# A change to a kernel

A Trainium2 kernel in raw Bass. Each change is traced through the code before it is run; then its result is given, and at the end why.

## The kernel

This version passes the check below. Parts that the changes do not touch are left out, as marked.

~~~python
from contextlib import ExitStack
from typing import Any, NamedTuple
import numpy as np
import concourse.bass as bass
from concourse import mybir
F32 = mybir.dt.float32
F16 = mybir.dt.float16
F32R = mybir.dt.float32r
BF16 = mybir.dt.bfloat16
I16 = mybir.dt.int16
I32 = mybir.dt.int32
ACT = mybir.ActivationFunctionType
ALU = mybir.AluOpType
AX_X = mybir.AxisListType.X
P = 128
BANK = 512
SLOTS = 4
UNROLL = 4
LN_EPS, RMS_EPS = 1e-5, 1e-6
QK_SCALE = 1.0 / 128.0
QK_LIFT = 32.0
GELU_C0 = float(np.sqrt(2.0 / np.pi))
GELU_C1 = GELU_C0 * 0.044715
ACT_FRAC, W_FRAC = 16.0, 64.0
Q_MIN, Q_MAX = -128.0, 127.0
ROTARY_BASE = 2500
W_PEAK = 2.0 ** -15
W_FLOOR = 1e-33
TURN = (1, 0, 2, 3)
V_DROP = 16.0
EXPONENT = 0x7F800000
class Batch(NamedTuple):
    off: int
    def plus(self, d):
        return Batch(self.off + d)
    def inside(self, total):
        return 0 <= self.off < total
    def has(self, d):
        return self.off >= d
    @property
    def at(self):
        return slice(self.off, self.off + 1)
def done(j):
    return j.off + 1
def landed_once(j):
    return 16 * (j.off + 1)
def landed(j):
    return 16 * (j.off // SLOTS) + 16
def is_first(j):
    return j.off == 0
def decoder_layer(nc, x, ctx_rows, ctx_cols, wq, wk, wv, wo, w1_cols, b1, w2_cols, b2, tables, out):
    B, T, M = x.shape
    S = ctx_rows.shape[1]
    _, H, D = wq.shape
    HD = H * D
    F = b1.shape[0]
    MC = M // P
    FC = F // P
    SC = 3
    SP = S // SC
    HH = H // 2
    HALF = D // 2
    VW = D + 1
    OH = BANK // VW
    assert S == SC * SP and D == P and HH * T <= BANK and SP <= P and B % SLOTS == 0 and T % 16 == 0
    with ExitStack() as stack:
        def sb(name, shape, dt=F32):
            return stack.enter_context(nc.sbuf_tensor(name, shape, dt))
        def sem(name):
            return stack.enter_context(nc.semaphore(name))
# ... lines 71 to 130 left out
        xn2 = sb("xn2", [T, M])
# ... lines 132 to 147 left out
        psum = stack.enter_context(nc.psum_tensor("psum", [P, 8, BANK], F32))
# ... lines 149 to 175 left out
        y1_added, y2_added, y_ready, x2_done, x2_stats_done, x2_rstd_done = map(sem, ("y1_added", "y2_added", "y_ready", "x2_done", "x2_stats_done", "x2_rstd_done"))
        xn2_done, xn2T_ready, xn2T_copied, h_ready, h_squared, h_u_done = map(sem, ("xn2_done", "xn2T_ready", "xn2T_copied", "h_ready", "h_squared", "h_u_done"))
        tanh_done, g_done, ctxout_ready, x3_done, x3_stats_done, x3_rstd_done = map(sem, ("tanh_done", "g_done", "ctxout_ready", "x3_done", "x3_stats_done", "x3_rstd_done"))
        x3b_done, xq_int_done, xq_done, f0_ready, f1_ready, f0_int_done = map(sem, ("x3b_done", "xq_int_done", "xq_done", "f0_ready", "f1_ready", "f0_int_done"))
        f1_int_done, f0_q_done, f1_q_done, f2_ready, out_done, q_squared = map(sem, ("f1_int_done", "f0_q_done", "f1_q_done", "f2_ready", "out_done", "q_squared"))
# ... lines 181 to 201 left out
            def load_weights():
                sp.wait_ge(w_lo_done, 3 * MC)
                sp.dma_start(w1_raw, w1_cols).then_inc(w1_in, 16)
                sp.dma_start(w2_raw, w2_cols).then_inc(w2_in, 16)
            def load_ctxT(j):
                sp.dma_start(ctxT[:, j.off % 2], ctx_cols[j.at].rearrange("o (c p) s -> (o p) c s", p=P)).then_inc(
                    ctxT_landed[j.off % SLOTS], 16)
            def transpose_xq(j):
                sp.wait_ge(xq_done, done(j))
                sp.dma_start_transpose(xqT[:, :, :], xq[:, :]).then_inc(xqT_landed, 16)
            def load_x(j):
                if j.off < 2:
                    return
                if j.has(4):
                    sp.wait_ge(x2_done, done(j.plus(-4)))
                sp.dma_start(x_in[:, j.off % SLOTS, :], x[j.at].rearrange("o t m -> (o t) m")).then_inc(x_landed[j.off % SLOTS], 16)
            def transpose_k(j):
                sp.wait_ge(k_lo_done, done(j))
                sp.dma_start_transpose(qkT[:, 1], qk16[:, 1].rearrange("t l n -> t (l n)")).then_inc(kT_landed, 16)
            def store_out(j):
                if j.off >= B - 2:
                    sp.wait_ge(out_done, done(j))
                sp.dma_start(out[j.at].rearrange("o t m -> (o t) m"), y_out[:, j.off % SLOTS, :]).then_inc(out_stored[j.off % SLOTS], 16)
            def transpose_q(j):
                sp.wait_ge(q_lo_done, done(j))
                sp.dma_start_transpose(qkT[:, 0], qk16[:, 0].rearrange("t l n -> t (l n)")).then_inc(qT_landed, 16)
            def transpose_o(j):
                sp.wait_ge(o_lo_done, done(j))
                sp.dma_start_transpose(oT16[:, :, :], o16[:, :, :].rearrange("t l n -> t (l n)")).then_inc(oT_landed, 16)
            def load_ctx(j):
                sp.dma_start(ctx_in[:, j.off % 2], ctx_rows[j.at].rearrange("o (p c) m -> (o p) c m", c=SC)).then_inc(
                    ctx_landed[j.off % SLOTS], 16)
            def transpose_x(j):
                sp.wait_ge(xn_lo_done, done(j))
                if j.has(1):
                    sp.wait_ge(v1_ready, done(j.plus(-1)))
                sp.dma_start_transpose(xT16[:, :, :], xn16[:, :, :].rearrange("t l n -> t (l n)")).then_inc(xT_landed, 16)
            def body(i):
                a, c, d, e, g, i = (Batch(i + 3), Batch(i + 1), Batch(i - 0), Batch(i - 1), Batch(i - 3), Batch(i - 5))
                if e.inside(B):
                    load_ctxT(e)
                if g.inside(B):
                    transpose_xq(g)
                if a.inside(B):
                    load_x(a)
                if c.inside(B):
                    if c.off == 0:
                        load_weights()
                    transpose_k(c)
                if i.inside(B):
                    store_out(i)
                if c.inside(B):
                    transpose_q(c)
                if d.inside(B):
                    transpose_o(d)
                if e.inside(B):
                    load_ctx(e)
                if a.inside(B):
                    transpose_x(a)
# ... lines 261 to 273 left out
            def carry_wait():
                pool.tensor_tensor(pool_cell[:, :], pool_cell[:, :], pool_cell[:, :], ALU.mult)
            def root_weights():
                for n in TURN:
                    pool.wait_ge(w_sq_done, TURN.index(n) + 1)
                    pool.tensor_tensor(w_root[:, n:n + 1], w_sq[:, n:n + 1], nhalf[:, 0:1], ALU.pow).then_inc(w_root_done, 1)
            def variance_x(j):
                pool.wait_ge(x_stats_done, done(j))
                pool.tensor_tensor(ve[0][:, :], mv[0][:, 1:2], ln_eps[:, :], ALU.add).then_inc(x_var_done, 1)
            def add_b2(j):
                if j.has(1):
                    pool.wait_ge(out_done, done(j.plus(-1)))
                pool.tensor_tensor(x3b[:, :], x3[:, :], b2_rows[:, :], ALU.add).then_inc(x3b_done, 1)
            def root_x(j):
                pool.wait_ge(x_var_done, done(j))
                pool.tensor_tensor(rstd[0][:, :], ve[0][:, :], nhalf[0:T, 0:1], ALU.pow).then_inc(x_rstd_done, 1)
            def turn_k(j):
                pool.wait_ge(k_sin_done, done(j))
                pool.tensor_tensor(turn_c[:, 1, :], turn_c[:, 1, :], turn_s[:, 1, :], ALU.add).then_inc(k_turned, 1)
            def rms_root_k(j):
                pool.wait_ge(k_summed, done(j))
                if is_first(j):
                    pool.wait_ge(eps_done, TURN.index(1) + 1)
                pool.tensor_tensor(ms[:, 1, :], ss[:, 1, :], rms_eps[:, 1, :], ALU.add).then_inc(k_ms_done, 1)
                pool.wait_ge(k_ms_done, done(j))
                pool.tensor_tensor(rms[:, 1, :], ms[:, 1, :], nhalf[0:T, 0:H], ALU.pow).then_inc(k_rms_done, 1)
            def mask_later_keys(j):
                pool.wait_ge(exp_done, done(j))
                carry_wait()
                p = p_sb.rearrange("k (h t) -> k h t", h=H)
                pool.affine_select(out=p, in_=p, compare_op=ALU.is_ge, fill=0.0, base=0,
                                   pattern=[[0, H], [1, T]], channel_multiplier=-1).then_inc(p_done, 1)
            def root_x3(j):
                pool.wait_ge(x3_stats_done, done(j))
                pool.tensor_tensor(rstd[2][:, :], ve[2][:, :], nhalf[0:T, 0:1], ALU.pow).then_inc(x3_rstd_done, 1)
            def rms_root_q(j):
                pool.wait_ge(q_summed, done(j))
                if is_first(j):
                    pool.wait_ge(eps_done, TURN.index(0) + 1)
                pool.tensor_tensor(ms[:, 0, :], ss[:, 0, :], rms_eps[:, 0, :], ALU.add).then_inc(q_ms_done, 1)
                pool.wait_ge(q_ms_done, done(j))
                pool.tensor_tensor(rms[:, 0, :], ms[:, 0, :], nhalf[0:T, 0:H], ALU.pow).then_inc(q_rms_done, 1)
            def root_x2(j):
                pool.wait_ge(x2_stats_done, done(j))
                pool.tensor_tensor(ve[1][:, :], mv[1][:, 1:2], ln_eps[:, :], ALU.add).then_inc(x2_var_done, 1)
                pool.wait_ge(x2_var_done, done(j))
                pool.tensor_tensor(rstd[1][:, :], ve[1][:, :], nhalf[0:T, 0:1], ALU.pow).then_inc(x2_rstd_done, 1)
            def body(i):
                a, b, c, d, f, g = (Batch(i + 3), Batch(i + 2), Batch(i + 1), Batch(i - 0), Batch(i - 2), Batch(i - 3))
                if a.inside(B):
                    variance_x(a)
                if g.inside(B):
                    add_b2(g)
                if a.inside(B):
                    root_x(a)
                    if a.off == 0:
                        root_weights()
                if b.inside(B):
                    turn_k(b)
                    rms_root_k(b)
                if c.inside(B):
                    mask_later_keys(c)
                if f.inside(B):
                    root_x3(f)
                if b.inside(B):
                    rms_root_q(b)
                if d.inside(B):
                    root_x2(d)
# ... lines 342 to 344 left out
        def _(dve):
            def fixed(out_, in_):
                return dve.tensor_scalar(out_, in_, Q_MAX, Q_MIN, ALU.min, ALU.max)
            def heads(ap):
                return ap.rearrange("t (h d) -> t h d", h=H)
            def turn_cos(w, ps):
                return dve.tensor_tensor(turn_c[:, w, :].rearrange("t (b h d) -> t b h d", b=2, d=D),
                                         ps.rearrange("t b (h d) -> t b h d", d=D),
                                         cos_t[:, :].unsqueeze(1).unsqueeze(1).broadcast_to([T, 2, HH, D]), ALU.mult)
            def turn_sin(w, ps):
                halves = ps.rearrange("t b (h two f) -> t (b h) two f", two=2, f=HALF)[:, :, ::-1, :]
                table = sin_t[:, :].rearrange("t (two f) -> t two f", two=2).unsqueeze(1).broadcast_to([T, H, 2, HALF])
                return dve.tensor_tensor(turn_s[:, w, :].rearrange("t (h two f) -> t h two f", two=2, f=HALF), halves, table, ALU.mult)
            def bound_weights(n):
                dve.wait_ge(w_summed, TURN.index(n) + 1)
                dve.tensor_scalar(w_sq[:, n:n + 1], w_sum_ps[:, n:n + 1], W_FLOOR, None, ALU.max).then_inc(w_sq_done, 1)
            def lift_weights(n):
                dve.wait_ge(w_root_done, TURN.index(n) + 1)
                dve.tensor_scalar(w_lift[:, n:n + 1].bitcast(I32), w_root[:, n:n + 1].bitcast(I32), EXPONENT, None,
                                  ALU.bitwise_and).then_inc(w_lift_done, 1)
                dve.wait_ge(w_lift_done, TURN.index(n) + 1)
                lift = w_lift[0:T, n:n + 1]
                if n < 2:
                    if n == TURN[0]:
                        dve.wait_ge(const_done, 6)
                    dve.tensor_scalar(rms_eps[:, n, :], eps_0[:, :], lift, lift, ALU.mult, ALU.mult).then_inc(eps_done, 1)
            def split_projection(n):
                for c in range(MC):
                    dve.wait_ge(w_hi_done, TURN.index(n) * MC + c + 1)
                    dve.scalar_tensor_tensor(out=wqkv[:, 1, c, n, :], in0=w_raw[:, c, n, :], scalar=w_lift[:, n:n + 1],
                                             in1=wqkv[:, 0, c, n, :], op0=ALU.mult, op1=ALU.subtract).then_inc(w_lo_done, 1)
            def split_wo():
                dve.wait_ge(wo_done, 1)
                dve.scalar_tensor_tensor(out=wo16[:, 1, :, :], in0=wo_raw[:, :, :], scalar=w_lift[:, 3:4], in1=wo16[:, 0, :, :],
                                         op0=ALU.mult, op1=ALU.subtract).then_inc(wo_done, 1)
                dve.tensor_scalar(o_unit[:, :], w_lift[0:T, 2:3], w_lift[0:T, 3:4], 1.0 / V_DROP,
                                  ALU.mult, ALU.mult).then_inc(o_unit_done, 1)
                dve.wait_ge(o_unit_done, 1)
                dve.reciprocal(y_unit[:, :], o_unit[:, :]).then_inc(y_unit_done, 1)
            def prepare_projections():
                one, two, three = TURN[0:3]
                bound_weights(one)
                bound_weights(two)
                lift_weights(one)
                lift_weights(two)
                split_projection(one)
                bound_weights(three)
                lift_weights(three)
                split_projection(two)
                split_projection(three)
                dve.wait_ge(table_in, 32)
            def prepare_wo():
                bound_weights(3)
                lift_weights(3)
                split_wo()
            def clip_weights(n):
                dve.wait_ge(w_int_done, n + 1)
                dst = (w1T[:, :, :, :].rearrange("p m c f -> p (m c f)"), w2T[:, :, :].rearrange("p c m -> p (c m)"))[n]
                fixed(dst, (w1_int[:, :], w2_int[:, :])[n]).then_inc(w_q_done, 1)
            def fixed_biases():
                dve.wait_ge(b_in, 32)
                dve.tensor_scalar(b1_int[:, :], b1_raw[:, :], W_FRAC, None, ALU.mult).then_inc(b_int_done, 1)
                dve.tensor_scalar(b2_int[:, :], b2_raw[:, :], W_FRAC, None, ALU.mult).then_inc(b_int_done, 1)
                dve.wait_ge(b_int_done, 2)
                fixed(b1_clip[:, :], b1_int[:, :]).then_inc(b_clip_done, 1)
                fixed(b2_clip[:, :], b2_int[:, :]).then_inc(b_clip_done, 1)
                dve.wait_ge(b_clip_done, 2)
                dve.tensor_scalar(b1_col[:, :], b1_clip[:, :], ACT_FRAC / W_FRAC, None, ALU.mult).then_inc(b_done, 1)
                dve.tensor_scalar(b2_rows[:, :], b2_clip[:, :], 1.0 / W_FRAC, None, ALU.mult).then_inc(b_done, 1)
            def invert_sums(j):
                dve.wait_ge(o_ready, done(j))
                full = H // OH
                rest = H - full * OH
                for ps, hs, nb in ((o_ps[:, 0:full, :], slice(0, full * OH), full),
                                   (o_ps[:, full:full + 1, 0:rest * VW], slice(full * OH, H), 1)):
                    last = dve.reciprocal(rden[:, hs].rearrange("t (b h) -> t b h", b=nb).unsqueeze(3),
                                          ps.rearrange("t b (h e) -> t b h e", e=VW)[:, :, :, D:VW])
                last.then_inc(rden_done, 1)
            def stats_x2(j):
                dve.wait_ge(x2_done, done(j))
                dve.bn_stats(stat[1][:, :], x2[:, j.off % 2, :]).then_inc(x2_bn_done, 1)
                dve.wait_ge(x2_bn_done, done(j))
                dve.memset(wait_cell[:, 1:2], 0.0)
                dve.bn_aggr(mv[1][:, :], stat[1][:, :]).then_inc(x2_stats_done, 1)
            def split_q(j):
                dve.wait_ge(q_hi1_done, done(j))
                for h in range(H):
                    at = slice(h * D, (h + 1) * D)
                    last = dve.scalar_tensor_tensor(out=qk16[:, 0, 1, at], in0=turn_c[:, 0, at], scalar=rms[:, 0, h:h + 1],
                                                    in1=qk16[:, 0, 0, at], op0=ALU.mult, op1=ALU.subtract)
                last.then_inc(q_lo_done, 1)
            def normalise_x2(j):
                dve.wait_ge(x2_rstd_done, done(j))
                dve.tensor_scalar(xn2[:, :], x2[:, j.off % 2, :], mv[1][:, 0:1], rstd[1][:, 0:1], ALU.subtract, ALU.mult).then_inc(xn2_done, 1)
            def stats_x(j):
                dve.wait_ge(x_landed[j.off % SLOTS], landed(j))
                dve.bn_stats(stat[0][:, :], x_in[:, j.off % SLOTS, :]).then_inc(x_bn_done, 1)
                dve.wait_ge(x_bn_done, done(j))
                dve.memset(wait_cell[:, 0:1], 0.0)
                dve.bn_aggr(mv[0][:, :], stat[0][:, :]).then_inc(x_stats_done, 1)
            def residual_out(j):
                dve.wait_ge(f2_ready, done(j))
                if j.has(4):
                    dve.wait_ge(out_stored[(j.plus(-4)).off % SLOTS], landed(j.plus(-4)))
                if j.off == B - 1:
                    dve.wait_ge(x3b_done, done(j))
                dve.scalar_tensor_tensor(out=y_out[:, j.off % SLOTS, :], in0=f2_ps, scalar=1.0 / (ACT_FRAC * W_FRAC),
                                         in1=x3b[:, :], op0=ALU.mult, op1=ALU.add).then_inc(out_done, 1)
            def split_o(j):
                dve.wait_ge(o_hi_done, done(j))
                dve.tensor_tensor(o16[:, 1, :], on[:, :], o16[:, 0, :], ALU.subtract).then_inc(o_lo_done, 1)
            def turn_cos_k(j):
                dve.wait_ge(k_squared, done(j))
                turn_cos(1, k_ps).then_inc(k_cos_done, 1)
            def turn_sin_k(j):
                turn_sin(1, k_ps).then_inc(k_sin_done, 1)
            def residual_ctx(j):
                dve.wait_ge(ctxout_ready, done(j))
                if j.has(1):
                    dve.wait_ge(x3b_done, done(j.plus(-1)))
                dve.scalar_tensor_tensor(out=x3[:, :], in0=ctx_ps, scalar=0.5, in1=x2[:, j.off % 2, :], op0=ALU.mult, op1=ALU.add).then_inc(x3_done, 1)
            def sum_squares_k(j):
                dve.tensor_reduce(ss[:, 1, :], heads(sq[:, 1, :]), AX_X, ALU.add).then_inc(k_summed, 1)
            def turn_cos_q(j):
                dve.wait_ge(q_squared, done(j))
                if 1 <= j.off <= 4:
                    dve.wait_ge(q_lo_done, done(j.plus(-1)))
                turn_cos(0, q_ps).then_inc(q_cos_done, 1)
            def normalise_x(j):
                dve.wait_ge(x_rstd_done, done(j))
                dve.tensor_scalar(xn1[:, :], x_in[:, j.off % SLOTS, :], mv[0][:, 0:1], rstd[0][:, 0:1],
                                  ALU.subtract, ALU.mult).then_inc(xn_done, 1)
            def stats_x3(j):
                dve.wait_ge(x3_done, done(j))
                dve.bn_stats(stat[2][:, :], x3[:, :]).then_inc(x3_bn_done, 1)
                dve.wait_ge(x3_bn_done, done(j))
                dve.memset(wait_cell[:, 2:3], 0.0)
                dve.bn_aggr(mv[2][:, :], stat[2][:, :]).then_inc(x3_mv_done, 1)
                dve.wait_ge(x3_mv_done, done(j))
                dve.tensor_scalar(ve[2][:, :], mv[2][:, 1:2], LN_EPS, 1.0 / ACT_FRAC ** 2, ALU.add, ALU.mult).then_inc(x3_stats_done, 1)
            def gelu_inner(j):
                dve.wait_ge(h_squared, done(j))
                dve.scalar_tensor_tensor(out=h_t[:, :], in0=h_sq[:, :], scalar=GELU_C0, in1=h_ps, op0=ALU.add, op1=ALU.mult).then_inc(h_u_done, 1)
            def clip_hidden1(j):
                if j.off >= B - 2:
                    dve.wait_ge(f1_int_done, done(j))
                dve.tensor_scalar(f_q[:, 1 * FC // 2:2 * FC // 2, :].rearrange("p c t -> p (c t)"),
                                  f_int[:, 1 * FC // 2 * T:2 * FC // 2 * T], Q_MAX, None, ALU.min).then_inc(f1_q_done, 1)
            def split_xn(j):
                dve.wait_ge(xn_hi_done, done(j))
                dve.tensor_tensor(xn16[:, 1, :], xn1[:, :], xn16[:, 0, :], ALU.subtract).then_inc(xn_lo_done, 1)
            def sum_squares_q(j):
                dve.tensor_reduce(ss[:, 0, :], heads(sq[:, 0, :]), AX_X, ALU.add).then_inc(q_summed, 1)
            def turn_sin_q(j):
                turn_sin(0, q_ps).then_inc(q_sin_done, 1)
            def quantise_x3(j):
                dve.wait_ge(x3_rstd_done, done(j))
                dve.tensor_scalar(xq_int[:, :], x3[:, :], mv[2][:, 0:1], rstd[2][:, 0:1], ALU.subtract, ALU.mult).then_inc(xq_int_done, 1)
            def turn_q(j):
                dve.wait_ge(q_sin_done, done(j))
                dve.tensor_tensor(turn_c[:, 0, :], turn_c[:, 0, :], turn_s[:, 0, :], ALU.add).then_inc(q_turned, 1)
            def clip_hidden0(j):
                if j.off >= B - 4:
                    dve.wait_ge(f0_int_done, done(j))
                dve.tensor_scalar(f_q[:, 0 * FC // 2:1 * FC // 2, :].rearrange("p c t -> p (c t)"),
                                  f_int[:, 0 * FC // 2 * T:1 * FC // 2 * T], Q_MAX, None, ALU.min).then_inc(f0_q_done, 1)
            def clip_x3(j):
                dve.wait_ge(xq_int_done, done(j))
                fixed(xq[:, :], xq_int[:, :]).then_inc(xq_done, 1)
            def gelu_outer(j):
                dve.wait_ge(tanh_done, done(j))
                dve.scalar_tensor_tensor(out=g[:, :], in0=h_t[:, :], scalar=1.0, in1=h_ps, op0=ALU.add, op1=ALU.mult).then_inc(g_done, 1)
            def residual_attention(j):
                dve.wait_ge(y0_added, done(j))
                if is_first(j):
                    dve.wait_ge(y_unit_done, 1)
                dve.scalar_tensor_tensor(out=x2[:, j.off % 2, :], in0=y_ps, scalar=y_unit[:, 0:1], in1=x_in[:, j.off % SLOTS, :],
                                         op0=ALU.mult, op1=ALU.add).then_inc(x2_done, 1)
            def split_k(j):
                dve.wait_ge(k_hi0_done, done(j))
                dve.tensor_tensor(qk16[:, 1, 1, :], kn[:, :], qk16[:, 1, 0, :], ALU.subtract).then_inc(k_lo_done, 1)
            def body(i):
                b, c, d, e, f, g, h, i = (Batch(i + 2), Batch(i + 1), Batch(i - 0), Batch(i - 1), Batch(i - 2), Batch(i - 3), Batch(i - 4), Batch(i - 5))
                if e.inside(B):
                    invert_sums(e)
                if f.inside(B):
                    stats_x2(f)
                if d.inside(B):
                    split_q(d)
                    if d.off == 0:
                        clip_weights(0)
                        clip_weights(1)
                        fixed_biases()
                if f.inside(B):
                    normalise_x2(f)
                if b.inside(B):
                    stats_x(b)
                if i.inside(B):
                    residual_out(i)
                if e.inside(B):
                    split_o(e)
                if c.inside(B):
                    if c.off == 0:
                        prepare_wo()
                    turn_cos_k(c)
                    turn_sin_k(c)
                if g.inside(B):
                    residual_ctx(g)
                if c.inside(B):
                    sum_squares_k(c)
                    turn_cos_q(c)
                if b.inside(B):
                    normalise_x(b)
                if g.inside(B):
                    stats_x3(g)
                if f.inside(B):
                    gelu_inner(f)
                if h.inside(B):
                    clip_hidden1(h)
                if b.inside(B):
                    split_xn(b)
                    if b.off == 0:
                        prepare_projections()
                if c.inside(B):
                    sum_squares_q(c)
                    turn_sin_q(c)
                if g.inside(B):
                    quantise_x3(g)
                if c.inside(B):
                    turn_q(c)
                if h.inside(B):
                    clip_hidden0(h)
                if g.inside(B):
                    clip_x3(g)
                if f.inside(B):
                    gelu_outer(f)
                if e.inside(B):
                    residual_attention(e)
                if c.inside(B):
                    split_k(c)
            for i in range(-3, B + 5):
                body(i)
        @block.scalar
        def _(act):
            def copy(dst, src):
                return act.activation(dst, src, ACT.Copy)
            def square_projection(n):
                for c in range(MC):
                    act.wait_ge(qkv_in[n * MC + c], 16)
                    act.activation(wqkv[:, 0, c, n, :].bitcast(BF16), w_raw[:, c, n, :], ACT.Square, scale=W_PEAK,
                                   accum_out=w_sum[:, n, c:c + 1]).then_inc(w_squared, 1)
            def round_projection(n):
                for c in range(MC):
                    act.wait_ge(w_lift_done, TURN.index(n) + 1)
                    act.activation(wqkv[:, 0, c, n, :], w_raw[:, c, n, :], ACT.Copy, scale=w_lift[:, n:n + 1]).then_inc(w_hi_done, 1)
            def prepare_projections():
                one, two, three = TURN[0:3]
                square_projection(one)
                square_projection(two)
                round_projection(one)
                square_projection(three)
                round_projection(two)
                round_projection(three)
            def prepare_wo():
                act.wait_ge(wo_in, 16)
                for c in range(MC):
                    act.activation(wo16[:, 0, c * HH:(c + 1) * HH, :].bitcast(BF16), wo_raw[:, c * HH:(c + 1) * HH, :], ACT.Square,
                                   scale=W_PEAK, accum_out=w_sum[:, 3, c:c + 1]).then_inc(w_squared, 1)
                act.wait_ge(w_lift_done, 4)
                act.activation(wo16[:, 0, :, :], wo_raw[:, :, :], ACT.Copy, scale=w_lift[:, 3:4]).then_inc(wo_done, 1)
            def round_weights(n):
                act.wait_ge((w1_in, w2_in)[n], 16)
                act.activation((w1_int[:, :], w2_int[:, :])[n], (w1_raw, w2_raw)[n], ACT.Copy, scale=W_FRAC).then_inc(w_int_done, 1)
            def square_h(j):
                act.wait_ge(h_ready, done(j))
                act.activation(h_sq[:, :], h_ps, ACT.Square, scale=GELU_C1 ** 0.5).then_inc(h_squared, 1)
            def relu0(j):
                if j.off >= B - 2:
                    act.wait_ge(f0_ready, done(j))
                if is_first(j):
                    act.wait_ge(b_done, 2)
                for c in range(0 * FC // 2, 1 * FC // 2):
                    last = act.activation(f_int[:, c * T:(c + 1) * T], f0_ps[:, (c % (FC // 2)) * T:(c % (FC // 2) + 1) * T],
                                          ACT.Relu, bias=b1_col[:, c:c + 1], scale=1.0 / W_FRAC)
                last.then_inc(f0_int_done, 1)
            def round_xn(j):
                act.wait_ge(xn_done, done(j))
                copy(xn16[:, 0, :], xn1[:, :]).then_inc(xn_hi_done, 1)
            def softmax_exp(j):
                act.wait_ge(s_ready, done(j))
                act.activation(p_sb[:, :].rearrange("k (b n) -> k b n", b=2), s_ps, ACT.Exp, scale=QK_SCALE / QK_LIFT ** 2).then_inc(exp_done, 1)
            def tanh_h(j):
                act.wait_ge(h_u_done, done(j))
                act.activation(h_t[:, :], h_t[:, :], ACT.Tanh).then_inc(tanh_done, 1)
            def scale_k1(j):
                act.wait_ge(k_rms_done, done(j))
                for h in range(1 * HH, 2 * HH):
                    last = act.activation(kn[:, h * D:(h + 1) * D], turn_c[:, 1, h * D:(h + 1) * D],
                                          ACT.Copy, scale=rms[:, 1, h:h + 1])
                last.then_inc(k_normed1, 1)
            def scale_k0(j):
                for h in range(0 * HH, 1 * HH):
                    last = act.activation(kn[:, h * D:(h + 1) * D], turn_c[:, 1, h * D:(h + 1) * D],
                                          ACT.Copy, scale=rms[:, 1, h:h + 1])
                last.then_inc(k_normed0, 1)
            def round_k0(j):
                act.wait_ge(k_normed0, done(j))
                copy(qk16[:, 1, 0, :], kn[:, :]).then_inc(k_hi0_done, 1)
            def round_q0(j):
                act.wait_ge(q_turned, done(j))
                act.wait_ge(q_rms_done, done(j))
                for h in range(0 * HH, 1 * HH):
                    last = act.activation(qk16[:, 0, 0, h * D:(h + 1) * D], turn_c[:, 0, h * D:(h + 1) * D],
                                          ACT.Copy, scale=rms[:, 0, h:h + 1])
                last.then_inc(q_hi0_done, 1)
            def round_q1(j):
                for h in range(1 * HH, 2 * HH):
                    last = act.activation(qk16[:, 0, 0, h * D:(h + 1) * D], turn_c[:, 0, h * D:(h + 1) * D],
                                          ACT.Copy, scale=rms[:, 0, h:h + 1])
                last.then_inc(q_hi1_done, 1)
            def normalise_o1(j):
                act.wait_ge(rden_done, done(j))
                for h in range(1 * HH, 2 * HH):
                    last = act.activation(on[:, h * D:(h + 1) * D], o_ps[:, h // OH, (h % OH) * VW:(h % OH) * VW + D],
                                          ACT.Copy, scale=rden[:, h:h + 1])
                last.then_inc(o1_normed, 1)
            def normalise_o0(j):
                for h in range(0 * HH, 1 * HH):
                    last = act.activation(on[:, h * D:(h + 1) * D], o_ps[:, h // OH, (h % OH) * VW:(h % OH) * VW + D],
                                          ACT.Copy, scale=rden[:, h:h + 1])
                last.then_inc(o0_normed, 1)
            def round_o(j):
                act.wait_ge(o0_normed, done(j))
                copy(o16[:, 0, :], on[:, :]).then_inc(o_hi_done, 1)
            def square_k(j):
                act.wait_ge(k_ready, done(j))
                act.activation(sq[:, 1, :].rearrange("t (b n) -> t b n", b=2), k_ps, ACT.Square,
                               scale=1.0 / (D ** 0.5 * QK_LIFT)).then_inc(k_squared, 1)
            def copy_v1(j):
                copy(v_sb[:, 1 * HH:2 * HH, 0:D], v1_ps.rearrange("t (h d) -> t h d", d=D)).then_inc(v1_copied, 1)
            def copy_v0(j):
                copy(v_sb[:, 0 * HH:1 * HH, 0:D], v0_ps.rearrange("t (h d) -> t h d", d=D)).then_inc(v0_copied, 1)
            def square_q(j):
                act.wait_ge(q_ready, done(j))
                act.activation(sq[:, 0, :].rearrange("t (b n) -> t b n", b=2), q_ps, ACT.Square,
                               scale=1.0 / (D ** 0.5 * QK_LIFT)).then_inc(q_squared, 1)
            def copy_xn2T(j):
                act.wait_ge(xn2T_ready, done(j))
                copy(xn2T[:, :, :].rearrange("p c t -> p (c t)"), xn2T_ps).then_inc(xn2T_copied, 1)
            def relu1(j):
                act.wait_ge(f1_ready, done(j))
                if is_first(j):
                    act.wait_ge(b_done, 2)
                for c in range(1 * FC // 2, 2 * FC // 2):
                    last = act.activation(f_int[:, c * T:(c + 1) * T], f1_ps[:, (c % (FC // 2)) * T:(c % (FC // 2) + 1) * T],
                                          ACT.Relu, bias=b1_col[:, c:c + 1], scale=1.0 / W_FRAC)
                last.then_inc(f1_int_done, 1)
            def body(i):
                c, d, e, f, g, h, i = (Batch(i + 1), Batch(i - 0), Batch(i - 1), Batch(i - 2), Batch(i - 3), Batch(i - 4), Batch(i - 5))
                if g.inside(B):
                    square_h(g)
                if i.inside(B):
                    relu0(i)
                if c.inside(B):
                    round_xn(c)
                    if c.off == 0:
                        prepare_projections()
                if e.inside(B):
                    softmax_exp(e)
                if g.inside(B):
                    tanh_h(g)
                if d.inside(B):
                    scale_k1(d)
                    scale_k0(d)
                    round_k0(d)
                    round_q0(d)
                    round_q1(d)
                if e.inside(B):
                    normalise_o1(e)
                    normalise_o0(e)
                    round_o(e)
                if c.inside(B):
                    if c.off == 0:
                        prepare_wo()
                    square_k(c)
                if d.inside(B):
                    copy_v1(d)
                    copy_v0(d)
                    if d.off == 0:
                        round_weights(0)
                        round_weights(1)
                if c.inside(B):
                    square_q(c)
                if f.inside(B):
                    copy_xn2T(f)
                if h.inside(B):
                    relu1(h)
            for i in range(-3, B + 5):
                body(i)
        @block.tensor
        def _(pe):
            def sum_weights(n):
                turn = TURN.index(n)
                if turn == 0:
                    pe.wait_ge(const_done, 6)
                else:
                    pe.wait_ge(w_sq_done, turn)
                pe.wait_ge(w_squared, (turn + 1) * MC)
                for c in range(MC):
                    last = pe.matmul(w_sum_ps[:, n:n + 1], ones_pp[:, :], w_sum[:, n, c:c + 1], start=c == 0, stop=c == MC - 1)
                last.then_inc(w_summed, 1)
            def project(w, n, dst, j):
                for c in range(MC):
                    if is_first(j):
                        pe.wait_ge(w_lo_done, TURN.index(w) * MC + c + 1)
                    cols = slice(n * BANK, (n + 1) * BANK)
                    hi, lo = xT16[:, c, :], xT16[:, MC + c, :]
                    pe.matmul(dst, hi, wqkv[:, 0, c, w, cols], start=c == 0, stop=False)
                    pe.matmul(dst, hi, wqkv[:, 1, c, w, cols], start=False, stop=False)
                    last = pe.matmul(dst, lo, wqkv[:, 0, c, w, cols], start=False, stop=c == MC - 1)
                return last
            def project_out(heads, j, first, last):
                if is_first(j):
                    pe.wait_ge(wo_done, 2)
                for h in heads:
                    pe.matmul(y_ps, oT16[:, h, :], wo16[:, 0, h, :], start=first and h == heads[0], stop=False)
                    pe.matmul(y_ps, oT16[:, h, :], wo16[:, 1, h, :], start=False, stop=False)
                    product = pe.matmul(y_ps, oT16[:, H + h, :], wo16[:, 0, h, :], start=False, stop=last and h == heads[-1])
                return product
            def transpose_rows(dst, src):
                for c in range(MC):
                    last = pe.transpose(dst[:, c * T:(c + 1) * T], src[:, c * P:(c + 1) * P], ident[0:T, 0:T])
                return last
            def out_units(j):
                if j.plus(2).inside(B):
                    pe.wait_ge(g_done, done(j.plus(2)))
                if j.off >= B - 2:
                    pe.wait_ge(f0_q_done, done(j))
                for c in range(FC):
                    last = pe.matmul(f2_ps, f_q[:, c, :], w2T[:, c, :], start=c == 0, stop=c == FC - 1)
                last.then_inc(f2_ready, 1)
            def project_k(j):
                pe.wait_ge(xT_landed, landed_once(j))
                if j.has(3):
                    pe.wait_ge(x2_done, done(j.plus(-3)))
                project(1, 0, k_ps[:, 0, :], j)
                project(1, 1, k_ps[:, 1, :], j).then_inc(k_ready, 1)
            def project_q(j):
                if j.has(2):
                    pe.wait_ge(o0_normed, done(j.plus(-2)))
                if j.off == 1:
                    pe.wait_ge(q_sin_done, done(j.plus(-1)))
                project(0, 0, q_ps[:, 0, :], j)
                project(0, 1, q_ps[:, 1, :], j).then_inc(q_ready, 1)
            def ctx_out(j):
                pe.wait_ge(ctx_landed[j.off % SLOTS], landed(j))
                if j.plus(3).inside(B):
                    pe.wait_ge(v1_copied, done(j.plus(3)))
                for c in range(SC):
                    last = pe.matmul(ctx_ps, g[:, c * T:(c + 1) * T], ctx_in[:, j.off % 2, c, :], start=c == 0, stop=c == SC - 1)
                last.then_inc(ctxout_ready, 1)
            def transpose_xn2(j):
                if j.has(3):
                    pe.wait_ge(out_done, done(j.plus(-3)))
                if j.off < 3:
                    pe.wait_ge(xn2_done, done(j))
                if is_first(j):
                    pe.wait_ge(ident_in, 16)
                transpose_rows(xn2T_ps, xn2).then_inc(xn2T_ready, 1)
            def hidden_units1(j):
                pe.wait_ge(xqT_landed, landed_once(j))
                if j.plus(4).inside(B):
                    pe.wait_ge(v0_copied, done(j.plus(4)))
                if is_first(j):
                    pe.wait_ge(w_q_done, 2)
                for c in range(1 * FC // 2, 2 * FC // 2):
                    for m in range(MC):
                        last = pe.matmul(f1_ps[:, (c % (FC // 2)) * T:(c % (FC // 2) + 1) * T], w1T[:, m, c, :], xqT[:, m, :],
                                         start=m == 0, stop=m == MC - 1)
                last.then_inc(f1_ready, 1)
            def hidden_units0(j):
                if j.off == 28:
                    pe.wait_ge(o0_normed, done(j.plus(3)))
                if is_first(j):
                    pe.wait_ge(w_q_done, 2)
                for c in range(0 * FC // 2, 1 * FC // 2):
                    for m in range(MC):
                        last = pe.matmul(f0_ps[:, (c % (FC // 2)) * T:(c % (FC // 2) + 1) * T], w1T[:, m, c, :], xqT[:, m, :],
                                         start=m == 0, stop=m == MC - 1)
                last.then_inc(f0_ready, 1)
            def ctx_hidden(j):
                pe.wait_ge(xn2T_copied, done(j))
                pe.wait_ge(ctxT_landed[j.off % SLOTS], landed(j))
                for c in range(SC):
                    for m in range(MC):
                        last = pe.matmul(h_ps[:, c * T:(c + 1) * T], ctxT[:, j.off % 2, m, c * SP:(c + 1) * SP], xn2T[:, m, :],
                                         start=m == 0, stop=m == MC - 1)
                last.then_inc(h_ready, 1)
            def scores(j):
                pe.wait_ge(qT_landed, landed_once(j))
                pe.wait_ge(kT_landed, landed_once(j))
                if j.plus(1).inside(B):
                    pe.wait_ge(k_sin_done, done(j.plus(1)))
                for h in range(H):
                    dst = s_ps[:, h // HH, (h % HH) * T:(h % HH + 1) * T]
                    q_hi, q_lo, k_hi, k_lo = qkT[:, 0, h, :], qkT[:, 0, H + h, :], qkT[:, 1, h, :], qkT[:, 1, H + h, :]
                    pe.matmul(dst, k_hi, q_hi, start=True, stop=False)
                    pe.matmul(dst, k_hi, q_lo, start=False, stop=False)
                    last = pe.matmul(dst, k_lo, q_hi, start=False, stop=True)
                last.then_inc(s_ready, 1)
            def project_v0(j):
                if j.has(5):
                    pe.wait_ge(f1_int_done, done(j.plus(-5)))
                if 1 <= j.off <= 2:
                    pe.wait_ge(v0_copied, done(j.plus(-1)))
                project(2, 0, v0_ps, j).then_inc(v0_ready, 1)
            def project_v1(j):
                if j.has(4):
                    pe.wait_ge(x3_done, done(j.plus(-4)))
                project(2, 1, v1_ps, j).then_inc(v1_ready, 1)
            def project_out1(j):
                pe.wait_ge(oT_landed, landed_once(j))
                if j.plus(1).inside(B):
                    pe.wait_ge(exp_done, done(j.plus(1)))
                project_out(range(2, 4), j, first=True, last=False).then_inc(y1_added, 1)
            def project_out3(j):
                project_out(range(6, 8), j, first=False, last=False).then_inc(y_ready, 1)
            def project_out2(j):
                project_out(range(4, 6), j, first=False, last=False).then_inc(y2_added, 1)
            def project_out0(j):
                project_out(range(0, 2), j, first=False, last=True).then_inc(y0_added, 1)
            def weigh_values(j):
                pe.wait_ge(p_done, done(j))
                if j.plus(1).inside(B):
                    pe.wait_ge(q_sin_done, done(j.plus(1)))
                for h in range(H):
                    at = (h % OH) * VW
                    last = pe.matmul(o_ps[:, h // OH, at:at + VW], p_sb[:, h * T:(h + 1) * T], v_sb[:, h, :],
                                     start=h % OH == 0, stop=h % OH == OH - 1 or h == H - 1, skip_group_check=True)
                last.then_inc(o_ready, 1)
            def body(i):
                a, b, c, d, e, f, g = (Batch(i + 3), Batch(i + 2), Batch(i + 1), Batch(i - 0), Batch(i - 1), Batch(i - 2), Batch(i - 3))
                if g.inside(B):
                    out_units(g)
                if a.inside(B):
                    if a.off == 0:
                        sum_weights(1)
                        sum_weights(0)
                        sum_weights(2)
                    project_k(a)
                    if a.off == 0:
                        sum_weights(3)
                    project_q(a)
                if e.inside(B):
                    ctx_out(e)
                if d.inside(B):
                    if d.off == 0:
                        pe.wait_ge(w_sq_done, 4)
                    transpose_xn2(d)
                if f.inside(B):
                    hidden_units1(f)
                    hidden_units0(f)
                if d.inside(B):
                    ctx_hidden(d)
                if b.inside(B):
                    scores(b)
                if a.inside(B):
                    project_v0(a)
                    project_v1(a)
                if c.inside(B):
                    project_out1(c)
                    project_out3(c)
                    project_out2(c)
                    project_out0(c)
                if b.inside(B):
                    weigh_values(b)
            for i in range(-3, B + 5):
                body(i)
def tables_of(T, D):
    half = D // 2
    freqs = np.power(np.float32(ROTARY_BASE), -np.arange(half, dtype=np.float32) / np.float32(half)).astype(np.float32)
    rad = (np.arange(T, dtype=np.float32)[:, None] * freqs[None, :]).astype(np.float32)
    cos, sin = np.cos(rad), np.sin(rad)
    rows = np.zeros((P + 2 * T, P), np.float32)
    rows[0:P] = np.eye(P, dtype=np.float32)
    rows[P:P + T] = np.concatenate([cos, cos], axis=1)
    rows[P + T:] = np.concatenate([-sin, sin], axis=1)
    return rows
def columns_of(ctx_1024, w1, w2):
    B, S, M = ctx_1024.shape
    F = w1.shape[0]
    ctx_cols = ctx_1024.reshape(B, S // 3, 3, M).transpose(0, 3, 2, 1).reshape(B, M, S)
    w1_cols = w1.reshape(P, F // P, M // P, P).transpose(3, 2, 1, 0).reshape(P, F * M // P)
    w2_cols = w2.reshape(M, P, F // P).transpose(1, 2, 0).reshape(P, F * M // P)
    return ctx_cols, w1_cols, w2_cols
def kernel(x, ctx_1024, L0_attn_wq, L0_attn_wk, L0_attn_wv, L0_attn_wo, L0_ffn_w1, L0_ffn_b1, L0_ffn_w2, L0_ffn_b2):
    from concourse import bacc
    from concourse.bass_utils import run_bass_kernel_spmd
    nc = bacc.Bacc("TRN2", target_bir_lowering=False, num_devices=1)
    ctx_cols, w1_cols, w2_cols = columns_of(np.asarray(ctx_1024), np.asarray(L0_ffn_w1), np.asarray(L0_ffn_w2))
    given = {"x": x, "ctx_rows": ctx_1024, "ctx_cols": ctx_cols, "wq": L0_attn_wq, "wk": L0_attn_wk, "wv": L0_attn_wv, "wo": L0_attn_wo,
             "w1": w1_cols, "b1": L0_ffn_b1, "w2": w2_cols, "b2": L0_ffn_b2,
             "tables": tables_of(x.shape[1], L0_attn_wq.shape[2])}
    arrays = {f"in_{n}": np.ascontiguousarray(a) for n, a in given.items()}
    args = [nc.dram_tensor(n, a.shape, mybir.dt.from_np(a.dtype), kind="ExternalInput").ap() for n, a in arrays.items()]
    out = nc.dram_tensor("out_y", x.shape, F32, kind="ExternalOutput").ap()
    decoder_layer(nc, *args, out)
    result = run_bass_kernel_spmd(nc, [arrays], core_ids=[0])
    return result.results[0]["out_y"]
~~~

## The check

Each version is built for the chip and then run in the instruction-level simulator with its race detector on. The run must end, and the outputs must be finite and agree with the reference within bounds. A version can fail by a data race, a semaphore race, a deadlock, NaN or inf, wrong values, a read of memory that it has not written, or a refusal by the build. The simulator fills memory that was never written with NaN and refuses most reads of bytes that still belong to an earlier tile.

## Change 1, to the kernel above

~~~diff
--- before.py
+++ after.py
@@ -527,8 +527,11 @@
                 b, c, d, e, f, g, h, i = (Batch(i + 2), Batch(i + 1), Batch(i - 0), Batch(i - 1), Batch(i - 2), Batch(i - 3), Batch(i - 4), Batch(i - 5))
                 if e.inside(B):
                     invert_sums(e)
+                last_x2 = f.off == B - 1
                 if f.inside(B):
                     stats_x2(f)
+                    if last_x2:
+                        residual_out(i)
                 if d.inside(B):
                     split_q(d)
                     if d.off == 0:
@@ -539,7 +542,7 @@
                     normalise_x2(f)
                 if b.inside(B):
                     stats_x(b)
-                if i.inside(B):
+                if i.inside(B) and not last_x2:
                     residual_out(i)
                 if e.inside(B):
                     split_o(e)
@@ -798,6 +801,8 @@
                 project(0, 1, q_ps[:, 1, :], j).then_inc(q_ready, 1)
             def ctx_out(j):
                 pe.wait_ge(ctx_landed[j.off % SLOTS], landed(j))
+                if j.off == B - 1:
+                    pe.wait_ge(g_done, done(j))
                 if j.plus(3).inside(B):
                     pe.wait_ge(v1_copied, done(j.plus(3)))
                 for c in range(SC):
@@ -806,7 +811,7 @@
             def transpose_xn2(j):
                 if j.has(3):
                     pe.wait_ge(out_done, done(j.plus(-3)))
-                if j.off < 3:
+                if j.off < 3 or j.off == B - 1:
                     pe.wait_ge(xn2_done, done(j))
                 if is_first(j):
                     pe.wait_ge(ident_in, 16)
@@ -884,6 +889,9 @@
                 last.then_inc(o_ready, 1)
             def body(i):
                 a, b, c, d, e, f, g = (Batch(i + 3), Batch(i + 2), Batch(i + 1), Batch(i - 0), Batch(i - 1), Batch(i - 2), Batch(i - 3))
+                last_ctx = e.off == B - 1
+                if last_ctx:
+                    ctx_out(e)
                 if g.inside(B):
                     out_units(g)
                 if a.inside(B):
@@ -895,7 +903,7 @@
                     if a.off == 0:
                         sum_weights(3)
                     project_q(a)
-                if e.inside(B):
+                if e.inside(B) and not last_ctx:
                     ctx_out(e)
                 if d.inside(B):
                     if d.off == 0:
@@ -911,12 +919,15 @@
                 if a.inside(B):
                     project_v0(a)
                     project_v1(a)
+                last_values = b.off == B - 1
                 if c.inside(B):
                     project_out1(c)
                     project_out3(c)
+                    if last_values:
+                        weigh_values(b)
                     project_out2(c)
                     project_out0(c)
-                if b.inside(B):
+                if b.inside(B) and not last_values:
                     weigh_values(b)
             for i in range(-3, B + 5):
                 body(i)
~~~

### Trace

**Step 1. The hunks.**
- DVE `body`: when `f.off == B - 1`, `residual_out(i)` moves to directly after `stats_x2(f)`. It touches `f2_ps`, `x3b`, `y_out`, `f2_ready` and `out_done`.
- DVE `body`: the old place gains `and not last_x2`.
- PE `ctx_out`: for `B - 1` a `g_done` wait is added.
- PE `transpose_xn2`: the `xn2_done` wait now also covers `B - 1`.
- PE `body`: `ctx_out(B-1)` moves ahead of `out_units(g)`. It touches `ctx_ps`, `g` and `ctx_in`.
- PE `body`: the old `ctx_out` place is guarded.
- PE `body`: `weigh_values(B-1)` moves between `project_out3(c)` and `project_out2(c)`, and its old place is guarded. It touches `o_ps`, `p_sb`, `v_sb` and `o_ready`.

B is not printed. The literal 28 beside `j.plus(3)` fits B = 32, which is used below. The bank layout is left out, so sharing is inferred only from the waits.

**Step 2. Are calls lost or doubled?** DVE: f = 31 at i = 33, where i−5 = 28, so `residual_out(28)` runs once. Its neighbours 27 (trip 32) and 29 (trip 34) keep the old place. PE: e = 31 at trip 32, so `ctx_out(31)` runs once. b = 31 at trip 29 with c = 30 inside, so `weigh_values(31)` runs once. Every semaphore that is waited for through `done(j)` still counts one per batch in ascending order, so `done(j)` keeps its meaning.

**Step 3. `residual_out(28)` without the wait that stood before it.** It used to follow `normalise_x2(31)`, which waits on `x2_rstd_done` 32. Pool trip 31 issues `add_b2(28)` before `root_x2(31)`, so that wait vouched for `x3b`. The function waits on `x3b_done` only for `j.off == B - 1`. Is `x3b` of batch 28 now unprotected? In DVE trip 32, `residual_ctx(29)` executes `dve.wait_ge(x3b_done, done(j.plus(-1)))`, that is `x3b_done` ≥ 29, which is batch 28. That precedes trip 33 on the same queue. The write is covered.

**Step 4. Its other operands.** `f2_ready` ≥ 29 is inside the function. `y_out` slot 0 waits for `out_stored` of batch 24. Between `stats_x2` and `normalise_x2`, the moved instruction touches neither `mv[1]` nor `stat[1]`, and the read of `mv[1]` still comes after the `x2_rstd_done` wait.

**Step 5. Who used `out_done` 29 as proof that xn2(31) was written?** `transpose_xn2(31)` waits `out_done` ≥ 29, and that increment now precedes `normalise_x2(31)`. The changed condition adds `pe.wait_ge(xn2_done, done(j))` = 32, incremented by the writer itself. Batches 3 to 30 keep the old DVE order: batch 30 is normalised at trip 32, before `residual_out(27)`. This dependency is carried across correctly.

**Step 6. Other users of `out_done` 29.** `add_b2(29)` overwrites `x3b` only after that read completed. Its source x3(29) was written in DVE trip 32, and `residual_ctx(30)` waits for `x3b_done` 30 before replacing it. `store_out(28)` has no own wait, but SP trip 33 first runs `transpose_xq(30)`, waiting `xq_done` 31, set late in DVE trip 33. The result still precedes it.

**Step 7. Can the early `f2_ready` wait deadlock?** `out_units(28)` is first in PE trip 31 and needs `g_done` 31, from DVE trip 32. PE trip 30 needs `o0_normed` 32 and `oT_landed` 512, fed by `invert_sums(31)` and `split_o(31)` in DVE trip 32. It also needs `out_done` for batch 27, likewise trip 32. Nothing here needs `normalise_x2(31)`, whose consumer comes after `out_units(28)` on PE. There is no cycle.

**Step 8. `ctx_out(31)` ahead of `out_units(29)`.** It reads g(31) and overwrites `ctx_ps`, whose batch 30 is read by `residual_ctx(30)` in DVE trip 33. Formerly `out_units(29)` supplied `g_done` ≥ 32. The added `pe.wait_ge(g_done, done(j))` is the same value. In DVE trip 33 `gelu_outer(31)` follows `residual_ctx(30)`, so `g_done` 32 covers both g and the old `ctx_ps` content. `ctx_in` has its own `ctx_landed` wait.

**Step 9. Does that new order starve something?** Both calls wait on `g_done` 32. Before `gelu_outer(31)`, DVE runs `clip_hidden0(29)`, which waits on `f0_int_done` 30 from `relu0(29)` in ACT trip 34. ACT then needs `h_ready` 32 and `f1_ready` 30, both issued in PE trip 31. `load_ctx(31)` in SP trip 32 needs `xq_done` 30, from DVE trip 32. None needs `f2_ready` 30. `out_units(29)` retains its own `g_done` wait, so `f_q` and `f2_ps` are as ordered as before.

**Step 10. `weigh_values(31)` inside the y accumulation.** Could `y_ps` and `o_ps` share a bank, so that `start` at `h % OH == 0` clears the open group's bits? The Trainium skill's PSUM page says such a start clears the whole bank on the written quadrants. `y_ps` reuse is tied to k and s by `x2_done` in `project_k` and `exp_done` in `project_out1`. `o_ps` is tied to q by `o0_normed` and `q_sin_done`. In the old order `weigh_values` followed `project_out0` with no wait for `x2_done`, so in a shared bank its writes would have been unordered with DVE's read of y. The banks are separate on the printed evidence.

**Step 11. Its data and old readers.** `p_done` ≥ 32 stays in the function. exp(31) in ACT trip 32 follows `copy_v1(31)`, `copy_v0(31)` and also `relu0(27)`, whose `f0_ps` may share a bank with `o_ps`. Reads of o(30) finished before `oT_landed` 496, taken by `project_out1(30)`, which still comes earlier.

**Step 12. Does `p_done` 32 need `y0_added` 31?** That one is now issued later. `project_out1(30)` already holds `exp_done` 32. `mask_later_keys(31)` in pool trip 30 follows `add_b2(27)`, which needs `out_done` 27. That comes from `residual_out(26)` in DVE trip 31, ahead of `residual_attention(30)` at the end of that trip. Its inputs `x2_rstd_done` 30 and `f2_ready` 27 are already available. The chain closes without `y0_added` 31.

**Step 13. Was `o_ready` 32 proof that `oT16` reads ended?** `transpose_o(31)` overwrites `oT16` after `o_lo_done` 32, from DVE trip 32. DVE had already waited on `y0_added` 31 in trip 31, so the late `project_out2(30)` and `project_out0(30)` reads are finished.

**Step 14. Weighing.** No fault was found. The riskiest accesses are the `x3b` read in the early `residual_out(28)`, closed by the `x3b_done` wait in `residual_ctx(29)`, and the `xn2` read, closed by the new `xn2_done` wait. Arithmetic and accumulation order within y and o are unchanged. The remaining doubt is the hidden bank layout. The forecast is a pass.

Verdict before the run: it passes the check (chance of passing: 93 in 100).

### Result

The version passed the check. It also gave the right result on a Trainium2 chip.

## Why change 1 passed

A near version failed with a data race:

~~~text
RaceCondition: Single-core race (core 0)
WRITE(xn2) without proper synchronization with prior op READ(xn2) which is PE instruction #3990, but this WRITE is only synchronized with PE instructions through #3986.
Prior Instruction I-10098 :  PE Matmult wait:S[out_done]>=29 out=[dt.float32@psum_set+1024:[[4096, 128], [1, 112]]] in=[dt.float32@ident_set:[[128, 112], [1, 112]], dt.float32@xn2_set:[[256, 112], [1, 128]]] start_tensor_calc=True stop_tensor_calc=True is_transpose=True tile_size=(128, 128) tile_position=(0, 0) 
[cut]
~~~

From that version to this one:

~~~diff
--- before.py
+++ after.py
@@ -812,5 +812,5 @@
                 if j.has(3):
                     pe.wait_ge(out_done, done(j.plus(-3)))
-                if j.off < 3:
+                if j.off < 3 or j.off == B - 1:
                     pe.wait_ge(xn2_done, done(j))
                 if is_first(j):
~~~

The easiest place to break was the read of `xn2` for the last batch. The old order on DVE was `normalise_x2(31)`, then `residual_out(28)`. So `out_done` ≥ 29 also told PE that `xn2` was written. The change puts `residual_out(28)` directly after `stats_x2(31)`, ahead of `normalise_x2(31)`, and that side meaning is lost. `transpose_xn2` now takes `pe.wait_ge(xn2_done, done(j))` under `j.off < 3 or j.off == B - 1`. That wait asks for 32, which only the write of batch 31 brings.

The near version lacked `or j.off == B - 1`. Its message names a PE transpose that waits `S[out_done]>=29`. By `done(j.plus(-3))` this is batch 31. It reads `xn2_set`, and a WRITE(xn2) is not ordered with it. The cut message does not show the writing instruction, but `normalise_x2` is the only printed writer of `xn2`, and the write of batch 31 is the only one left that can come after this read. The checker met the read first and reported the write as the late party. The rule comes from the code and the message: an increment vouches only for writes issued and finished before it.

The other moves hold by `x3b_done` ≥ 29 in `residual_ctx(29)`, by the added `g_done` wait for 32 in `ctx_out(31)`, and by `p_done` kept inside `weigh_values`.

The trace in hindsight. The forecast was right. Step 5 decided it: it saw that `out_done` 29 no longer proves the write of `xn2`, and closed that with the added `xn2_done` wait for 32; the near version's race confirms the danger. The trips and batch numbers of steps 2 to 13 recount correctly with B = 32. B is not printed, but the message's `out_done` ≥ 29 on the transpose fits batch 31 as the last. Step 10 rested on an inferred bank layout, because those lines are left out, and step 11 guessed a possible sharing of `f0_ps` and `o_ps`. The simulator pass and the separate chip run are consistent with both, but they do not show the layout itself or whether `f0_ps` and `o_ps` share a bank.

To carry over. When an instruction that increments a semaphore is moved ahead of a write on the same engine, list each waiter that used the increment as proof of that write, and check that it now waits on the write's own semaphore or on another increment that vouches for that write.
